# A change to a kernel

A Trainium2 kernel in raw Bass. Each change is traced through the code before it is run; then its result is given, and at the end why.

## The inputs

From the reference program:

~~~python
kernel_name = 'mk_conv_attn_hybrid_d2_conv_nchw128_r4_524494'
~~~

The reference program's inputs, by name, type and shape:

~~~text
x: float32 [8, 32, 16, 16]
L0_conv_w_off: float32 [18, 32, 3, 3]
L0_conv_b_off: float32 [18]
L0_conv_w_dcn: float32 [32, 32, 3, 3]
L1_attn_v_matrix: float32 [4, 8, 1, 32, 32]
L1_attn_q_matrix: float32 [4, 8, 1, 32, 32]
L1_ffn_gate_w: float32 [16, 32]
L1_ffn_gate_b: float32 [16]
L1_ffn_weight1: float32 [16, 33, 128]
L1_ffn_weight2: float32 [16, 129, 32]
~~~

## The kernel

This version passes the check below. Parts that the changes do not touch are left out, as marked.

~~~python
from contextlib import ExitStack
import numpy as np
import concourse.bass as bass
from concourse import mybir
F32 = mybir.dt.float32
ACT = mybir.ActivationFunctionType
ALU = mybir.AluOpType
AX = mybir.AxisListType
B, C, H, W = 8, 32, 16, 16
T = H * W
TAPS, KS = 9, 3
LAYERS, HEADS = 4, 8
E, HID, TOPK = 16, 128, 8
EPS = 1e-5
P = 128
GB = P // C
G = B // GB
PAIRS = GB // 2
BR = 4
BLOCKS = H // BR
BP = BR * W
UNITS = PAIRS * BLOCKS
WR = P // W
DENSE_ROWS = (0, WR)
LOCAL_ROWS = tuple(min(max(BR * j - 2, 0), H - WR) for j in range(BLOCKS))
NW = len(LOCAL_ROWS)
OC = 2 * TAPS
HATS = {"local": 4, "dense": 2}
RING = 3
def constants():
# ... lines 31 to 49 left out
    t["image_expert"] = np.tile(img[:, None] == np.arange(GB), (1, E))
# ... lines 51 to 56 left out
FIRST = ("identity", "pick_offsets")
def build(nc, ap):
# ... lines 59 to 61 left out
    with ExitStack() as ctx:
        def sb(name, shape):
            return ctx.enter_context(nc.sbuf_tensor(name, shape, F32))
        def sem(name):
            return ctx.enter_context(nc.semaphore(name))
        table = sb("table", [P, all_w])
        at = {}
        o = 0
        for n in list(FIRST) + [n for n in consts if n not in FIRST]:
            at[n] = table[:, o:o + consts[n].shape[1]]
            o += consts[n].shape[1]
        ident = at["identity"]
        same_image3 = at["same_image"].rearrange("p (b c) -> p b c", b=GB)
        x_in = [sb(f"x_in{g}", [P, T]) for g in range(G)]
        w_off = sb("w_off", [P, TAPS, GB * OC])
        b_off = sb("b_off", [P, 1])
        w_k47 = sb("w_k47", [P, 2, C])
        w_k8 = sb("w_k8", [P, P])
        q_t = sb("q_t", [P, LAYERS, HEADS * C])
        v_t = sb("v_t", [P, LAYERS, HEADS, C])
        v_d = sb("v_d", [P, LAYERS, HEADS, P])
        gate_w = sb("gate_w", [P, G, P])
        gate_b = sb("gate_b", [E, T])
# ... lines 85 to 100 left out
        is_near = ctx.enter_context(nc.sbuf_tensor("is_near", [1, 1], mybir.dt.int32))
        hat_y = sb("hat_y", [P, G, UNITS * TAPS * H])
        hat_x = sb("hat_x", [P, G, UNITS * TAPS * W])
        hats = sb("hats", [P, 2 * TAPS * T])
        wts = sb("wts", [P, 2, BLOCKS * TAPS * 2 * P])
        samp = sb("samp", [P, 2, 2, T])
        samp8 = sb("samp8", [P, T])
        x1 = [sb(f"x1_{g}", [P, T]) for g in range(G)]
        ln_sq = [sb(f"ln_sq{g}", [P, T]) for g in range(G)]
        ln_s = sb("ln_s", [P, 2, 7, G, 2 * GB])
        z_t = [[sb(f"z_t{n}_{g}", [P, 2, P]) for g in range(G)] for n in range(2)]
        z = [[sb(f"z{n}_{g}", [P, T]) for g in range(G)] for n in range(2)]
        gram = [sb(f"gram{g}", [P, P]) for g in range(G)]
        qg = [sb(f"qg{g}", [P, HEADS * C]) for g in range(G)]
        part = [sb(f"part{g}", [P, P]) for g in range(G)]
        step = [sb(f"step{g}", [P, P]) for g in range(G)]
        ga = [sb(f"ga{g}", [P, P]) for g in range(G)]
        x2 = [sb(f"x2_{g}", [P, T]) for g in range(G)]
        logit_r = sb("logit_r", [P, T])
        top = sb("top", [P, TOPK])
        neg_max = sb("neg_max", [P, 1])
        prob = sb("prob", [P, T])
        prob_s = sb("prob_s", [P, 2])
        chosen = sb("chosen", [P, T])
        route = sb("route", [P, T])
        route_t = sb("route_t", [P, 2, P])
        pool_d = sb("pool_d", [P, G, GB * E])
        pool_e = sb("pool_e", [P, E, B])
        hid = sb("hid", [P, P])
        ex_all = sb("ex_all", [P, 4, C])
        ex = sb("ex", [P, C])
        ex_d = sb("ex_d", [P, B, C])
        y = [sb(f"y{g}", [P, T]) for g in range(G)]
        bank = [ctx.enter_context(nc.psum_tensor(f"bank{i}", [P, 512], F32)) for i in range(8)]
        ring = bank[:RING]
        smp_ps = [bank[3], bank[4]]
        s8_ps = bank[5]
        conv_ps = bank[6]
        tok_ps = [bank[7], bank[6]]
        chain_ps = [bank[5], bank[4]]
        ch_ps = [bank[3], bank[2]]
        logit_ps = [bank[0], bank[1]]
        route_ps = [bank[1], bank[5]]
        pool_ps = [bank[4], bank[7]]
        warm_ps = bank[7]
        s = {n: sem(n) for n in (
            "x0_in", "x1_in", "tab0_in", "tab1_in", "woff_in", "wk_in", "qv_in", "ffn_in",
            "warm_set", "eps_set", "pad_set", "gn_var", "gn_std", "pad_done", "gn_done", "off_mm", "off_done", "gnt_mm",
            "gnt_done", "offt_mm", "offt_done", "dist_x", "abs_x", "hat_x", "dist_y", "abs_y", "hat_y", "near_n",
            "near_mm", "near_done", "vd_done", "prod", "tr_bank", "evac", "smp_mm", "smp0_done", "smp1_done",
            "s8_done", "conv_mm", "co_mm", "x1_done",
            "lg_mm", "top_done", "prob_done", "route_done", "rt_mm", "rt_done",
            "pl_mm", "pl_done", "sp_mm", "sp_done", "hid_mm", "hid_done", "ex_mm", "ex_done",
            "y_mm", "y_done", "out_done", "dve", "act")}
        for n in ("ln_mm", "ln_sq", "ln_var", "ln_std", "zt_done", "z_tr", "z_done", "gram_mm", "gram_done",
                  "qg_mm", "qg_done", "part_mm", "part_done", "step_mm", "step_done", "ga_mm", "ga_done",
                  "move_mm", "move_done", "next_mm", "att_mm", "x2_done"):
            s[n] = [sem(f"{n}{g}") for g in range(G)]
        block = ctx.enter_context(nc.Block())
        def windows(mode, j):
            return (j,) if mode == "local" else (0, NW - 1)
        def hats_of(mode, u):
            size = TAPS * P * len(windows(mode, 0))
            at_u = u % HATS[mode] * size
            return hats[:, at_u:at_u + size]
        def banks(mode, n, j):
            nw = len(windows(mode, 0))
            return n * TAPS * nw * BLOCKS // 4 + -(-TAPS * nw * (j + 1) // 4)
        PN = G * PAIRS
        U = PN * BLOCKS
        @block.sync
# ... lines 172 to 191 left out
        FFN_IN = 16 * 6
        PARTS = ((0, (0,)), (0, (1,)), (1, (0, 1)))
        def part_of(buf, k):
            g, pairs = PARTS[k]
            size = BLOCKS * TAPS * W
            return buf[:, g, pairs[0] * size:(pairs[-1] + 1) * size]
        def distance_x(eng, k):
            g, pairs = PARTS[k]
            n = len(pairs) * BLOCKS
            o = off_t[:, g, pairs[0] * BLOCKS * TAPS:(pairs[-1] + 1) * BLOCKS * TAPS, 1]
            eng.tensor_tensor(
                part_of(hat_x, k).rearrange("p (u n) -> p u n", u=n).rearrange("p u (k q) -> p u k q", k=TAPS),
                at["dx_base"].rearrange("p (k q) -> p k q", k=TAPS).unsqueeze(1).broadcast_to([P, n, TAPS, W]),
                o.rearrange("p (u k) -> p u k", k=TAPS).unsqueeze(3).broadcast_to([P, n, TAPS, W]),
                ALU.add).then_inc(s["dist_x"], 1)
        def distance_y(eng, k):
            g, pairs = PARTS[k]
            n = len(pairs)
            o = off_t[:, g, pairs[0] * BLOCKS * TAPS:(pairs[-1] + 1) * BLOCKS * TAPS, 0]
            eng.tensor_tensor(
                part_of(hat_y, k).rearrange("p (r n) -> p r n", r=n).rearrange("p r (u q) -> p r u q", q=H),
                at["dy_base"].rearrange("p (u q) -> p u q", q=H).unsqueeze(1).broadcast_to([P, n, BLOCKS * TAPS, H]),
                o.rearrange("p (r u) -> p r u", r=n).unsqueeze(3).broadcast_to([P, n, BLOCKS * TAPS, H]),
                ALU.add).then_inc(s["dist_y"], 1)
        @block.gpsimd
        def _(pool):
# ... lines 218 to 229 left out
            for l in range(LAYERS):
                pool.tensor_tensor(v_d[:, l].rearrange("p h (b c) -> p h b c", b=GB),
                                   v_t[:, l].unsqueeze(2).broadcast_to([P, HEADS, GB, C]),
                                   same_image3.unsqueeze(1).broadcast_to([P, HEADS, GB, C]),
                                   ALU.mult).then_inc(s["vd_done"], 1)
        @block.vector
        def _(dve):
            count = [0]
            def link(ins):
                count[0] += 1
                ins.then_inc(s["dve"], 1)
                dve.wait_ge(s["dve"], count[0])
            def newton(r, v, tmp, final, signal):
                link(dve.scalar_tensor_tensor(out=tmp, in0=r, scalar=-0.5, in1=r, op0=ALU.mult, op1=ALU.mult))
                link(dve.tensor_tensor(tmp, tmp, v, ALU.mult))
                ins = dve.scalar_tensor_tensor(out=final, in0=tmp, scalar=1.5, in1=r, op0=ALU.add, op1=ALU.mult)
                link(ins) if signal is None else ins.then_inc(signal, 1)
            def group_norm(g):
                dve.wait_ge(s["x0_in"] if g == 0 else s["x1_in"], 16)
                link(dve.bn_stats(gn_stats[:, g, :], x_in[g][:]))
                r = gn_r
# ... lines 251 to 257 left out
                dve.tensor_scalar(gn_pad[g][:, 1:H + 1, 1:W + 1], x_in[g][:].rearrange("p (h w) -> p h w", h=H),
                                  gn_mv[:, g, 0:1], r[:, g, 4:5], ALU.subtract, ALU.mult).then_inc(s["pad_done"], 1)
            def largest(g):
                dve.wait_ge(s["off_done"], g + 1)
                link(dve.tensor_reduce(near_max[:, g:g + 1], off[g][:], AX.X, ALU.max, apply_absolute_value=True))
            def count_near():
                dve.tensor_scalar(near_max[:], near_max[:], 1.0, 0.0, ALU.is_le, ALU.add,
                                  accum_out=near_n[:]).then_inc(s["near_n"], 1)
            def decide():
                dve.wait_ge(s["near_mm"], 1)
                dve.tensor_scalar(is_near[:], bank[6][0:1, 0:1], float(G * GB * TAPS), None,
                                  ALU.is_ge).then_inc(s["near_done"], 1)
            def hat(buf, k, absd, done):
                dve.wait_ge(s[absd], k + 1)
                d = part_of(buf, k)
                dve.tensor_scalar(d, d, 1.0, 1.0, ALU.min, ALU.subtract).then_inc(s[done], 1)
            def product(mode, u):
                nr, g, v = WR if mode == "local" else H, u // UNITS, u % UNITS
                if u in (0, BLOCKS, UNITS):
                    part = (0, BLOCKS, UNITS).index(u)
                    dve.wait_ge(s["hat_x"], part + 1)
                    dve.wait_ge(s["hat_y"], part + 1)
                old = u - HATS[mode]
                if old >= 0:
                    dve.wait_ge(s["tr_bank"], banks(mode, old // BLOCKS, old % BLOCKS))
                r0 = LOCAL_ROWS[v % BLOCKS] if mode == "local" else 0
                hy = hat_y[:, g, v * TAPS * H:(v + 1) * TAPS * H].rearrange("p (k q) -> p k q", k=TAPS)[:, :, r0:r0 + nr]
                hx = hat_x[:, g, v * TAPS * W:(v + 1) * TAPS * W].rearrange("p (k q) -> p k q", k=TAPS)
                out = hats_of(mode, u).rearrange("p (k m) -> p k m", k=TAPS).rearrange("p k (r q) -> p k r q", q=W)
                for taps in ((slice(0, 4), slice(4, TAPS)) if u == 0 else (slice(0, TAPS),)):
                    n = taps.stop - taps.start
                    dve.tensor_tensor(out[:, taps], hy[:, taps].unsqueeze(3).broadcast_to([P, n, nr, W]),
                                      hx[:, taps].unsqueeze(2).broadcast_to([P, n, nr, W]),
                                      ALU.mult).then_inc(s["prod"], 1)
            def sampled(n):
                dve.wait_ge(s["smp_mm"], n + 1)
                if n >= 1:
                    dve.wait_ge(s["conv_mm"], n)
                dve.tensor_copy(samp[:, 0].rearrange("p k t -> p (k t)"), smp_ps[0][:]).then_inc(s["smp0_done"], 1)
            def x1_sum(g):
                dve.wait_ge(s["co_mm"], g + 1)
                dve.tensor_tensor(x1[g][:], conv_ps[:, 0:T], x_in[g][:], ALU.add).then_inc(s["x1_done"], 1)
            def convolve(mode):
                for u in range(U):
                    product(mode, u)
                    n, j = divmod(u, BLOCKS)
                    if j == 2 and n >= 1:
                        sampled(n - 1)
                    if u == 2:
                        hat(hat_x, 1, "abs_x", "hat_x")
                    if u == 3:
                        hat(hat_y, 1, "abs_y", "hat_y")
                    if u == BLOCKS + 1:
                        hat(hat_x, 2, "abs_x", "hat_x")
                    if u == BLOCKS + 3:
                        hat(hat_y, 2, "abs_y", "hat_y")
                    if u == UNITS + 3:
                        x1_sum(0)
                    if u == UNITS + 6:
                        ln_variance(0, 0)
                    if u == UNITS + 7:
                        ln_scale(0, 0)
                gram_start(0)
                sampled(PN - 1)
                x1_sum(G - 1)
            seg = lambda a: a.rearrange("p (s c) -> p s c", c=C)
            def ln_variance(n, g):
                st = lambda k: ln_s[:, n, k, g, :]
                dve.wait_ge(s["ln_sq"][g], n + 1)
                dve.tensor_reduce(st(1), seg(ln_sq[g][:]), AX.X, ALU.add).then_inc(s["ln_var"][g], 1)
            def ln_scale(n, g):
                st = lambda k: ln_s[:, n, k, g, :]
                dve.wait_ge(s["ln_var"][g], n + 1)
                link(dve.tensor_scalar(st(2), st(1), 1.0 / C, EPS, ALU.mult, ALU.add))
                dve.wait_ge(s["ln_std"][g], n + 1)
                link(dve.reciprocal(st(4), st(3)))
                newton(st(4), st(2), st(5), st(6), None)
                dve.tensor_tensor(seg(z_t[n][g][:].rearrange("p h q -> p (h q)")), seg(tok_ps[g][:, 0:T]),
                                  st(6).unsqueeze(2).broadcast_to([P, 2 * GB, C]), ALU.mult).then_inc(s["zt_done"][g], 1)
            def gram_start(g):
                dve.wait_ge(s["gram_mm"][g], 1)
                dve.tensor_tensor(gram[g][:], tok_ps[g][:, 0:P], at["same_image"], ALU.mult).then_inc(s["gram_done"][g], 1)
            def chain_part(l, g):
                dve.wait_ge(s["part_mm"][g], l + 1)
                dve.scalar_tensor_tensor(out=part[g][:], in0=chain_ps[g][:, 0:P], scalar=1.0 / (T * HEADS),
                                         in1=at["first_identity"], op0=ALU.mult, op1=ALU.add).then_inc(s["part_done"][g], 1)
            def chain_step(l, g):
                dve.wait_ge(s["step_mm"][g], l + 1)
                dve.tensor_tensor(step[g][:], chain_ps[g][:, P:2 * P], at["same_image"],
                                  ALU.mult).then_inc(s["step_done"][g], 1)
            def chain_next(l, g):
                dve.wait_ge(s["next_mm"][g], l + 1)
                dve.tensor_copy(gram[g][:], chain_ps[g][:, 3 * P:4 * P]).then_inc(s["gram_done"][g], 1)
            def x2_sum(g):
                dve.wait_ge(s["att_mm"][g], 1)
                dve.tensor_tensor(x2[g][:], ch_ps[g][:, 0:T], x1[g][:], ALU.add).then_inc(s["x2_done"][g], 1)
            def experts():
                logit = logit_ps[0][:, 0:T]
                dve.wait_ge(s["lg_mm"], 1)
                dve.max(top[:], logit).then_inc(s["top_done"], 1)
                dve.wait_ge(s["top_done"], 1)
                dve.tensor_scalar(neg_max[:], top[:, 0:1], -1.0, None, ALU.mult).then_inc(s["top_done"], 1)
                link(dve.match_replace(logit_r[:], top[:], logit, -3.0e38))
                link(dve.tensor_tensor(chosen[:], logit, logit_r[:], ALU.not_equal))
                dve.wait_ge(s["prob_done"], 1)
                link(dve.reciprocal(prob_s[:, 1:2], prob_s[:, 0:1]))
                for h in range(2):
                    q = slice(h * P, (h + 1) * P)
                    dve.scalar_tensor_tensor(out=route[:, q], in0=prob[:, q], scalar=prob_s[:, 1:2], in1=chosen[:, q],
                                             op0=ALU.mult, op1=ALU.mult).then_inc(s["route_done"], 1)
                for g in range(G):
                    dve.wait_ge(s["pl_mm"], g + 1)
                    dve.tensor_tensor(pool_d[:, g], pool_ps[g][:, 0:GB * E], at["image_expert"],
                                      ALU.mult).then_inc(s["pl_done"], 1)
                dve.wait_ge(s["sp_mm"], 1)
                dve.tensor_tensor(pool_e[:].rearrange("p e (g b) -> p g e b", g=G),
                                  bank[5][:, 0:P].rearrange("p (g n) -> p g n", g=G)
                                  .rearrange("p g (e b) -> p g e b", e=E),
                                  at["quarter_expert"].unsqueeze(1).unsqueeze(3).broadcast_to([P, G, E, GB]),
                                  ALU.mult).then_inc(s["sp_done"], 1)
                dve.wait_ge(s["ex_mm"], 1)
                link(dve.tensor_tensor(ex_all[:], bank[7][:, 0:P].rearrange("p (e o) -> p e o", e=4),
                                       at["own_expert"].unsqueeze(2).broadcast_to([P, 4, C]), ALU.mult))
                link(dve.tensor_reduce(ex[:], ex_all[:].rearrange("p e o -> p o e"), AX.X, ALU.add))
                for g in range(G):
                    b = slice(g * GB, (g + 1) * GB)
                    dve.tensor_tensor(ex_d[:, b], ex[:].unsqueeze(1).broadcast_to([P, GB, C]),
                                      at["own_image"][:, b].unsqueeze(2).broadcast_to([P, GB, C]),
                                      ALU.mult).then_inc(s["ex_done"], 1)
                for g in range(G):
                    dve.wait_ge(s["y_mm"], g + 1)
# ... lines 389 to 398 left out
            hat(hat_x, 0, "abs_x", "hat_x")
            hat(hat_y, 0, "abs_y", "hat_y")
            largest(1)
            count_near()
            decide()
            dve.wait_ge(s["near_done"], 1)
            near_flag = dve.value_load(is_near[0:1, 0:1], min_val=0, max_val=1)
            links = count[0]
            with dve.If(near_flag):
                convolve("local")
            count[0] = links
            with dve.Else():
                convolve("dense")
            chain_part(0, 0)
            chain_step(0, 0)
            ln_variance(0, 1)
            ln_scale(0, 1)
            gram_start(1)
            chain_part(1, 0)
            for l in range(1, LAYERS):
                chain_step(l, 0)
                chain_part(l - 1, 1)
                if l == LAYERS - 1:
                    x2_sum(0)
                chain_step(l - 1, 1)
                chain_next(l - 1, 1)
                if l < LAYERS - 1:
                    chain_part(l + 1, 0)
            ln_variance(1, 0)
            ln_scale(1, 0)
            chain_part(LAYERS - 1, 1)
            chain_step(LAYERS - 1, 1)
            x2_sum(1)
            ln_variance(1, 1)
            ln_scale(1, 1)
            dve.wait_ge(s["ffn_in"], FFN_IN)
            experts()
        @block.scalar
        def _(act):
            act.dma_start(w_off[:], ap["w_off"]).then_inc(s["woff_in"], 16)
            act.wait_ge(s["eps_set"], 1)
            act.activation(prob[:, 0:1], eps[:, 0:1], ACT.Sqrt).then_inc(s["act"], 1)
            def group_norm(g):
                act.wait_ge(s["gn_var"], g + 1)
                act.activation(gn_r[:, g, 1:2], gn_mv[:, g, 1:2], ACT.Sqrt, bias=eps[:, 0:1]).then_inc(s["gn_std"], 1)
            def contiguous(g):
                act.wait_ge(s["pad_done"], g + 1)
                act.copy(gn[g][:].rearrange("p (h w) -> p h w", h=H),
                         gn_pad[g][:, 1:H + 1, 1:W + 1]).then_inc(s["gn_done"], 1)
            def offsets(g):
                act.wait_ge(s["off_mm"], g + 1)
                if g == 0:
                    act.wait_ge(s["woff_in"], 32)
                act.activation(off[g][:], bank[g][0:GB * OC, 0:T], ACT.Identity,
                               bias=b_off[0:GB * OC, 0:1]).then_inc(s["off_done"], 1)
            def windows_t(g):
                act.wait_ge(s["gnt_mm"], g + 1)
                act.copy(gn_t[g][:].rearrange("p w q -> p (w q)"), bank[2 + g][:]).then_inc(s["gnt_done"], 1)
            def magnitude(buf, k, dist, absd):
                act.wait_ge(s[dist], k + 1)
                d = part_of(buf, k)
                act.activation(d, d, ACT.Abs).then_inc(s[absd], 1)
            def sampled(n):
                act.wait_ge(s["smp_mm"], n + 1)
                if n >= 1:
                    act.wait_ge(s["conv_mm"], n)
                act.copy(samp[:, 1].rearrange("p k t -> p (k t)"), smp_ps[1][:]).then_inc(s["smp1_done"], 1)
                g, pr = divmod(n, PAIRS)
                if pr == PAIRS - 1:
                    if g:
                        act.wait_ge(s["co_mm"], g)
                    act.copy(samp8[:], s8_ps[:, 0:T]).then_inc(s["s8_done"], 1)
            def convolve(mode):
                nw = len(windows(mode, 0))
                per = TAPS * BLOCKS * nw // 4
                for n in range(PN):
                    if n >= 2:
                        act.wait_ge(s["smp_mm"], n - 1)
                    for i in range(per):
                        if n >= 1 and i == 2 * TAPS * nw // 4:
                            sampled(n - 1)
                        if n == PN - 1 and i == TAPS * nw // 4:
                            ln_square(0, 0)
                        if n == PN - 1 and i == 3 * TAPS * nw // 4:
                            ln_root(0, 0)
                        if n == 0 and i == 3 * TAPS * nw // 4:
                            magnitude(hat_x, 2, "dist_x", "abs_x")
                        if n == 1 and i == 2 * TAPS * nw // 4:
                            magnitude(hat_y, 2, "dist_y", "abs_y")
                        f = n * per + i
                        act.wait_ge(s["tr_bank"], f + 1)
                        act.copy(wts[:, n % 2, 512 * i:512 * i + 512], ring[f % RING][:]).then_inc(s["evac"], 1)
                sampled(PN - 1)
            def ln_square(n, g):
                act.wait_ge(s["ln_mm"][g], n + 1)
                act.activation(ln_sq[g][:], tok_ps[g][:, 0:T], ACT.Square).then_inc(s["ln_sq"][g], 1)
            def ln_root(n, g):
                act.wait_ge(s["ln_var"][g], n + 1)
                act.activation(ln_s[:, n, 3, g, :], ln_s[:, n, 1, g, :], ACT.Sqrt, bias=eps[:, 0:1],
                               scale=1.0 / C).then_inc(s["ln_std"][g], 1)
            def z_copy(n, g):
                act.wait_ge(s["z_tr"][g], n + 1)
                act.copy(z[n][g][:], (ch_ps, tok_ps)[n][g][:, 0:T]).then_inc(s["z_done"][g], 1)
            def chain_heads(l, g):
                act.wait_ge(s["qg_mm"][g], l + 1)
                act.copy(qg[g][:], tok_ps[g][:, 0:HEADS * C]).then_inc(s["qg_done"][g], 1)
            def chain_gram(l, g):
                act.wait_ge(s["ga_mm"][g], l + 1)
                act.copy(ga[g][:], chain_ps[g][:, 2 * P:3 * P]).then_inc(s["ga_done"][g], 1)
            def chain_next(l, g):
                act.wait_ge(s["next_mm"][g], l + 1)
                act.copy(gram[g][:], chain_ps[g][:, 3 * P:4 * P]).then_inc(s["gram_done"][g], 1)
            def chain_move(l, g):
                act.wait_ge(s["move_mm"][g], l + 1)
                act.copy(z[0][g][:], ch_ps[g][:, 0:T]).then_inc(s["move_done"][g], 1)
            for g in range(G):
                group_norm(g)
            for g in range(G):
                contiguous(g)
            offsets(0)
            magnitude(hat_x, 0, "dist_x", "abs_x")
            magnitude(hat_y, 0, "dist_y", "abs_y")
            offsets(1)
            windows_t(0)
            windows_t(1)
            magnitude(hat_x, 1, "dist_x", "abs_x")
            magnitude(hat_y, 1, "dist_y", "abs_y")
            act.wait_ge(s["offt_mm"], 2)
            act.copy(off_t[:, 1].rearrange("p u a -> p (u a)"), bank[5][:, 0:UNITS * OC]).then_inc(s["offt_done"], 1)
            act.wait_ge(s["near_done"], 1)
            near_flag = act.value_load(is_near[0:1, 0:1], min_val=0, max_val=1)
            with act.If(near_flag):
                convolve("local")
            with act.Else():
                convolve("dense")
            chain_heads(0, 0)
            z_copy(0, 0)
            ln_square(0, 1)
            chain_gram(0, 0)
            ln_root(0, 1)
            chain_next(0, 0)
            chain_move(0, 0)
            chain_heads(1, 0)
            z_copy(0, 1)
            for l in range(1, LAYERS):
                chain_heads(l - 1, 1)
                if l < LAYERS - 1:
                    chain_gram(l, 0)
                    chain_next(l, 0)
                chain_gram(l - 1, 1)
                if l < LAYERS - 1:
                    chain_move(l, 0)
                    chain_heads(l + 1, 0)
                    chain_move(l - 1, 1)
            ln_square(1, 0)
            ln_root(1, 0)
            chain_heads(LAYERS - 1, 1)
            chain_move(LAYERS - 2, 1)
            z_copy(1, 0)
            ln_square(1, 1)
            ln_root(1, 1)
            act.wait_ge(s["act"], 1)
            act.activation(prob[:, 0:1], eps[:, 0:1], ACT.Exp).then_inc(s["act"], 1)
            z_copy(1, 1)
            act.wait_ge(s["ffn_in"], FFN_IN)
            act.wait_ge(s["lg_mm"], 2)
            act.wait_ge(s["top_done"], 2)
            act.wait_ge(s["act"], 2)
            act.activation(prob[:], logit_ps[1][:, 0:T], ACT.Exp, bias=neg_max[:, 0:1],
                           accum_out=prob_s[:, 0:1]).then_inc(s["prob_done"], 1)
            for h in range(2):
                act.wait_ge(s["rt_mm"], h + 1)
                act.copy(route_t[:, h, :], route_ps[h][:, 0:P]).then_inc(s["rt_done"], 1)
            act.wait_ge(s["hid_mm"], 1)
            act.activation(hid[:], bank[6][:, 0:P], ACT.Gelu).then_inc(s["hid_done"], 1)
        @block.tensor
        def _(pe):
            def keep_busy(n):
                pe.wait_ge(s["warm_set"], 1)
                for _ in range(n):
                    pe.matmul(warm_ps[:, 0:T], warm[:, 0:P], warm[:], start=True, stop=True)
            def fill(n, out):
                for _ in range(n):
                    pe.matmul(out[:, 0:P // 2], warm[:, 0:P], warm[:, 0:P // 2], start=True, stop=True)
            def offsets(g, taps):
                pe.wait_ge(s["pad_done"], g + 1)
                if g == 0:
                    pe.wait_ge(s["woff_in"], 32)
                for t in taps:
                    dy, dx = divmod(t, KS)
                    mm = pe.matmul(bank[g][0:GB * OC, 0:T], w_off[:, t, :], gn_pad[g][:, dy:dy + H, dx:dx + W],
                                   start=(t == 0), stop=(t == TAPS - 1))
                if t == TAPS - 1:
                    mm.then_inc(s["off_mm"], 1)
            def windows_t(g):
                pe.wait_ge(s["gn_done"], g + 1)
                for w, r in enumerate(LOCAL_ROWS):
                    mm = pe.transpose(bank[2 + g][:, w * P:(w + 1) * P], gn[g][:, r * W:(r + WR) * W], ident)
                mm.then_inc(s["gnt_mm"], 1)
            def offsets_t(g):
                pe.wait_ge(s["off_done"], g + 1)
                if g == 0:
                    pe.wait_ge(s["tab0_in"], 16)
                out = bank[4 + g][:, 0:UNITS * OC].rearrange("p (r j c) -> p r j c", r=PAIRS, j=BLOCKS)
                pick = at["pick_offsets"][0:GB * OC].rearrange("p (r i c) -> p r i c", r=PAIRS, i=2)
                for j in range(BLOCKS):
                    for i in range(2):
                        mm = pe.matmul(out[i * BP:(i + 1) * BP, :, j, :], off[g][:, j * BP:(j + 1) * BP],
                                       pick[:, :, i, :], start=True, stop=True)
                mm.then_inc(s["offt_mm"], 1)
            def count_near():
                pe.wait_ge(s["tab1_in"], 16)
                pe.wait_ge(s["near_n"], 1)
                pe.matmul(bank[6][0:1, 0:1], near_n[:], at["row_channels"][0:GB * OC, :], start=True,
                          stop=True).then_inc(s["near_mm"], 1)
            def transposes(mode, u, half):
                n, j = divmod(u, BLOCKS)
                nw = len(windows(mode, 0))
                per = TAPS * BLOCKS * nw // 4
                pe.wait_ge(s["prod"], half + 1 if u == 0 else u + 2)
                for i in (range(4 * nw), range(4 * nw, TAPS * nw))[half]:
                    slot = j * TAPS * nw + i
# ... lines 621 to 650 left out
            def contract(n):
                g, pr = divmod(n, PAIRS)
                if n == 0:
                    pe.wait_ge(s["wk_in"], 32)
                if pr == 0 and g:
                    pe.wait_ge(s["x1_done"], g)
                pe.wait_ge(s["smp0_done"], n + 1)
                pe.wait_ge(s["smp1_done"], n + 1)
                for k in range(2):
                    for i in range(2):
                        b = 2 * pr + i
                        mm = pe.matmul(conv_ps[b * C:(b + 1) * C, 0:T], w_k47[:, k, :], samp[:, i, k, :],
                                       start=(k == 0), stop=False, tile_position=(0, b * C), skip_group_check=True)
                mm.then_inc(s["conv_mm"], 1)
                if pr == PAIRS - 1:
                    pe.wait_ge(s["s8_done"], g + 1)
                    pe.matmul(conv_ps[:, 0:T], w_k8[:], samp8[:], start=False, stop=True,
                              skip_group_check=True).then_inc(s["co_mm"], 1)
            def convolve(mode):
                pe.wait_ge(s["gnt_done"], G)
                for u in range(U):
                    transposes(mode, u, 0)
                    transposes(mode, u, 1)
                    if u > BLOCKS and u % BLOCKS == 2:
                        contract(u // BLOCKS - 1)
                    if u >= 2:
                        sample(mode, u - 2, 0)
                        sample(mode, u - 2, 1)
                    if u == UNITS + 3:
                        center(0, 0)
                for u in range(U - 2, U):
                    for i in range(2):
                        sample(mode, u, i)
                    if u == U - 2:
                        gram_start(0)
                pe.wait_ge(s["qv_in"], 32)
                chain_heads(0, 0)
                contract(PN - 1)
            def center(n, g):
                src = (x1, x2)[n]
                if n == 0:
                    pe.wait_ge(s["x1_done"], g + 1)
                else:
                    pe.wait_ge(s["x2_done"][g], 1)
                for h in range(2):
                    mm = pe.matmul(tok_ps[g][:, h * P:(h + 1) * P], src[g][:, h * P:(h + 1) * P], at["center"],
                                   start=True, stop=True)
                mm.then_inc(s["ln_mm"][g], 1)
            def gram_start(g):
                pe.wait_ge(s["zt_done"][g], 1)
                for h in range(2):
                    mm = pe.matmul(tok_ps[g][:, 0:P], z_t[0][g][:, h, :], z_t[0][g][:, h, :], start=(h == 0), stop=(h == 1))
                mm.then_inc(s["gram_mm"][g], 1)
            def z_back(n, g):
                pe.wait_ge(s["zt_done"][g], n + 1)
                for h in range(2):
                    mm = pe.transpose((ch_ps, tok_ps)[n][g][:, h * P:(h + 1) * P], z_t[n][g][:, h, :], ident)
                mm.then_inc(s["z_tr"][g], 1)
            def chain_heads(l, g):
                pe.wait_ge(s["gram_done"][g], l + 1)
                pe.matmul(tok_ps[g][:, 0:HEADS * C], gram[g][:], q_t[:, l, :], start=True, stop=True).then_inc(s["qg_mm"][g], 1)
            def chain_part(l, g):
                pe.wait_ge(s["qg_done"][g], l + 1)
                pe.wait_ge(s["vd_done"], l + 1)
                for k in range(HEADS // 4):
                    for r in range(4):
                        h = 4 * k + r
                        mm = pe.matmul(chain_ps[g][r * C:(r + 1) * C, 0:P], qg[g][:, h * C:(h + 1) * C], v_d[:, l, h, :],
                                       start=(k == 0), stop=(k == HEADS // 4 - 1), tile_position=(0, r * C),
                                       skip_group_check=True)
                mm.then_inc(s["part_mm"][g], 1)
            def chain_step(l, g):
                pe.wait_ge(s["part_done"][g], l + 1)
                pe.matmul(chain_ps[g][:, P:2 * P], at["spread"], part[g][:], start=True, stop=True).then_inc(s["step_mm"][g], 1)
            def chain_gram(l, g):
                pe.wait_ge(s["step_done"][g], l + 1)
                pe.matmul(chain_ps[g][:, 2 * P:3 * P], gram[g][:], step[g][:], start=True,
                          stop=True).then_inc(s["ga_mm"][g], 1)
            def chain_move(l, g, half):
                if l:
                    pe.wait_ge(s["move_done"][g], l)
                else:
                    pe.wait_ge(s["z_done"][g], 1)
                q = slice(half * P, (half + 1) * P)
                mm = pe.matmul(ch_ps[g][:, q], step[g][:], z[0][g][:, q], start=True, stop=True)
                if half == 1:
                    mm.then_inc(s["move_mm"][g], 1)
            def chain_next(l, g):
                pe.wait_ge(s["ga_done"][g], l + 1)
                pe.matmul(chain_ps[g][:, 3 * P:4 * P], step[g][:], ga[g][:], start=True, stop=True).then_inc(s["next_mm"][g], 1)
            def attend(g):
                pe.wait_ge(s["step_done"][g], LAYERS)
                pe.wait_ge(s["move_done"][g], LAYERS - 1)
                pe.matmul(ch_ps[g][:, 0:T], step[g][:], z[0][g][:], start=True, stop=True).then_inc(s["att_mm"][g], 1)
            def gate_start():
                pe.wait_ge(s["ffn_in"], FFN_IN)
                pe.wait_ge(s["z_done"][0], 2)
                for m in range(2):
                    pe.matmul(logit_ps[m][:, 0:T], at["expert_columns"][0:E, :], gate_b[:], start=True, stop=False)
                    pe.matmul(logit_ps[m][:, 0:T], gate_w[:, 0, :], z[1][0][:], start=False, stop=False)
            def experts():
                pe.wait_ge(s["z_done"][1], 2)
                for m in range(2):
                    pe.matmul(logit_ps[m][:, 0:T], gate_w[:, 1, :], z[1][1][:], start=False,
                              stop=True).then_inc(s["lg_mm"], 1)
                fill(8, bank[3])
                for h in range(2):
                    pe.wait_ge(s["route_done"], h + 1)
                    pe.transpose(route_ps[h][:, 0:P], route[:, h * P:(h + 1) * P], ident).then_inc(s["rt_mm"], 1)
                pe.matmul(bank[6][:, 0:P], b1[:], at["expert_columns"][0:E, :], start=True, stop=False,
                          skip_group_check=True)
                fill(2, bank[0])
                for h in range(2):
                    pe.wait_ge(s["rt_done"], h + 1)
                    for g in range(G):
# ... lines 766 to 768 left out
                        if h == 1:
                            mm.then_inc(s["pl_mm"], 1)
                fill(2, bank[0])
                pe.wait_ge(s["pl_done"], G)
                pe.matmul(bank[5][:, 0:P], at["spread"], pool_d[:].rearrange("p g q -> p (g q)"), start=True,
                          stop=True).then_inc(s["sp_mm"], 1)
                fill(3, bank[0])
                pe.wait_ge(s["sp_done"], 1)
                for j in range(E // 4):
                    mm = pe.matmul(bank[6][:, 4 * B * j:4 * B * (j + 1)], w1[:, j, :],
                                   pool_e[:, 4 * j:4 * j + 4, :].rearrange("p e i -> p (e i)"), start=False,
                                   stop=(j == E // 4 - 1), skip_group_check=True)
                mm.then_inc(s["hid_mm"], 1)
                pe.matmul(bank[7][:, 0:P], at["expert_columns"][0:E, :], b2[:].rearrange("e j o -> e (j o)"),
                          start=True, stop=False, skip_group_check=True)
                pe.wait_ge(s["hid_done"], 1)
                for q in range(4):
                    mm = pe.matmul(bank[7][q * 4 * B:(q + 1) * 4 * B, 0:P], hid[:, q * 4 * B:(q + 1) * 4 * B],
                                   w2[:, 4 * q:4 * q + 4, :].rearrange("p e o -> p (e o)"), start=False, stop=True,
                                   tile_position=(0, q * 4 * B), skip_group_check=True)
                mm.then_inc(s["ex_mm"], 1)
                fill(4, bank[0])
                for g in range(G):
                    pe.wait_ge(s["ex_done"], g + 1)
                    pe.wait_ge(s["x2_done"][g], 1)
                    pe.matmul(ch_ps[g][:, 0:T], ex_d[:, g * GB:(g + 1) * GB, :].rearrange("p b o -> p (b o)"), route[:],
                              start=True, stop=True).then_inc(s["y_mm"], 1)
            keep_busy(5)
            offsets(0, range(TAPS))
# ... lines 798 to 805 left out
            pe.wait_ge(s["near_done"], 1)
            near_flag = pe.value_load(is_near[0:1, 0:1], min_val=0, max_val=1)
            with pe.If(near_flag):
                convolve("local")
            with pe.Else():
                convolve("dense")
            z_back(0, 0)
            chain_part(0, 0)
            center(0, 1)
            chain_step(0, 0)
            chain_gram(0, 0)
            chain_move(0, 0, 0)
            chain_next(0, 0)
            chain_move(0, 0, 1)
            chain_heads(1, 0)
            fill(2, bank[1])
            gram_start(1)
            chain_part(1, 0)
            z_back(0, 1)
            for l in range(1, LAYERS):
                chain_heads(l - 1, 1)
                chain_step(l, 0)
                chain_part(l - 1, 1)
                if l < LAYERS - 1:
                    chain_gram(l, 0)
                    chain_move(l, 0, 0)
                else:
                    attend(0)
                chain_step(l - 1, 1)
                if l < LAYERS - 1:
                    chain_next(l, 0)
                    chain_move(l, 0, 1)
                chain_gram(l - 1, 1)
                if l < LAYERS - 1:
                    chain_heads(l + 1, 0)
                else:
                    center(1, 0)
                chain_next(l - 1, 1)
                if l < LAYERS - 1:
                    chain_move(l - 1, 1, 0)
                    chain_part(l + 1, 0)
                    chain_move(l - 1, 1, 1)
            chain_heads(LAYERS - 1, 1)
            chain_move(LAYERS - 2, 1, 0)
            chain_move(LAYERS - 2, 1, 1)
            chain_part(LAYERS - 1, 1)
            z_back(1, 0)
            chain_step(LAYERS - 1, 1)
            fill(2, bank[1])
            attend(1)
            center(1, 1)
            gate_start()
            fill(1, bank[3])
            z_back(1, 1)
            experts()
def kernel(x, L0_conv_w_off, L0_conv_b_off, L0_conv_w_dcn, L1_attn_v_matrix, L1_attn_q_matrix,
           L1_ffn_gate_w, L1_ffn_gate_b, L1_ffn_weight1, L1_ffn_weight2):
    import concourse.bacc as bacc
    from concourse.bass_utils import run_bass_kernel_spmd
    f = np.float32
    consts = constants()
    names = list(FIRST) + [n for n in consts if n not in FIRST]
    a = {"table": np.concatenate([consts[n] for n in names], axis=1)}
    a["x"] = np.asarray(x).reshape(G, P, T)
# ... lines 870 to 875 left out
    a["b_off"][:GB * OC, 0] = np.tile(np.asarray(L0_conv_b_off), GB)
# ... lines 877 to 881 left out
    a["w_k8"] = w8.reshape(P, P)
    q = np.asarray(L1_attn_q_matrix)[:, :, 0].transpose(3, 0, 1, 2).reshape(C, LAYERS, HEADS * C)
    a["q_t"] = np.tile(q, (GB, 1, 1))
    v = np.asarray(L1_attn_v_matrix)[:, :, 0].transpose(3, 0, 1, 2)
    a["v_t"] = np.tile(v, (GB, 1, 1, 1))
# ... lines 887 to 898 left out
    ap = {n: nc.dram_tensor("in_" + n, v.shape, F32, kind="ExternalInput").ap() for n, v in a.items()}
    ap["out"] = nc.dram_tensor("out", (G, P, T), F32, kind="ExternalOutput").ap()
# ... lines 901 to 904 left out
~~~

## The check

Each version is built for the chip and then run in the instruction-level simulator with its race detector on. The run must end, and the outputs must be finite and agree with the reference within bounds. A version can fail by a data race, a semaphore race, a deadlock, NaN or inf, wrong values, a read of memory that it has not written, or a refusal by the build. The simulator fills memory that was never written with NaN and refuses most reads of bytes that still belong to an earlier tile. The race detector takes semaphore waits and drains, with what follows from them, as order. Queue order serves between TensorE's matmuls and transposes, except in the row-tile case below; on another engine it does not order a compute instruction's write after an earlier compute instruction's read, whatever the distance. It also counts as data races, when nothing orders them, two engines on one PSUM bank and 32-partition quadrant, reads included; two matmuls from different row tiles of one tiling mode into one bank and quadrant; and two Pool instructions in which different Q7 cores both read or both write the same 16 partitions, the cores being counted from each operand's start partition. A wait on an engine's compute instruction covers its earlier compute instructions. Most reads of SBUF or PSUM bytes last written under another tensor's name are refused, padding included.

## Change 1, to the kernel above

~~~diff
--- before.py
+++ after.py
@@ -115,6 +115,7 @@
         part = [sb(f"part{g}", [P, P]) for g in range(G)]
         step = [sb(f"step{g}", [P, P]) for g in range(G)]
         ga = [sb(f"ga{g}", [P, P]) for g in range(G)]
+        gram_r = [sb(f"gram_r{g}", [P, P]) for g in range(G)]
         x2 = [sb(f"x2_{g}", [P, T]) for g in range(G)]
         logit_r = sb("logit_r", [P, T])
         top = sb("top", [P, TOPK])
@@ -142,6 +143,7 @@
         logit_ps = [bank[0], bank[1]]
         route_ps = [bank[1], bank[5]]
         pool_ps = [bank[4], bank[7]]
+        rep_ps = [bank[0], bank[1]]
         warm_ps = bank[7]
         s = {n: sem(n) for n in (
             "x0_in", "x1_in", "tab0_in", "tab1_in", "woff_in", "wk_in", "qv_in", "ffn_in",
@@ -153,7 +155,7 @@
             "pl_mm", "pl_done", "sp_mm", "sp_done", "hid_mm", "hid_done", "ex_mm", "ex_done",
             "y_mm", "y_done", "out_done", "dve", "act")}
         for n in ("ln_mm", "ln_sq", "ln_var", "ln_std", "zt_done", "z_tr", "z_done", "gram_mm", "gram_done",
-                  "qg_mm", "qg_done", "part_mm", "part_done", "step_mm", "step_done", "ga_mm", "ga_done",
+                  "qg_mm", "qg_done", "part_mm", "part_done", "rep_mm", "rep_done", "step_mm", "step_done", "ga_mm", "ga_done",
                   "move_mm", "move_done", "next_mm", "att_mm", "x2_done"):
             s[n] = [sem(f"{n}{g}") for g in range(G)]
         block = ctx.enter_context(nc.Block())
@@ -345,9 +347,13 @@
                 dve.wait_ge(s["step_mm"][g], l + 1)
                 dve.tensor_tensor(step[g][:], chain_ps[g][:, P:2 * P], at["same_image"],
                                   ALU.mult).then_inc(s["step_done"][g], 1)
+            def chain_gram(l, g):
+                dve.wait_ge(s["ga_mm"][g], l + 1)
+                dve.tensor_tensor(ga[g][:], rep_ps[g][:, P:2 * P], at["same_image"],
+                                  ALU.mult).then_inc(s["ga_done"][g], 1)
             def chain_next(l, g):
                 dve.wait_ge(s["next_mm"][g], l + 1)
-                dve.tensor_copy(gram[g][:], chain_ps[g][:, 3 * P:4 * P]).then_inc(s["gram_done"][g], 1)
+                dve.tensor_copy(gram[g][:], chain_ps[g][:, 2 * P:3 * P]).then_inc(s["gram_done"][g], 1)
             def x2_sum(g):
                 dve.wait_ge(s["att_mm"][g], 1)
                 dve.tensor_tensor(x2[g][:], ch_ps[g][:, 0:T], x1[g][:], ALU.add).then_inc(s["x2_done"][g], 1)
@@ -411,16 +417,20 @@
                 convolve("dense")
             chain_part(0, 0)
             chain_step(0, 0)
+            chain_gram(0, 0)
             ln_variance(0, 1)
             ln_scale(0, 1)
             gram_start(1)
             chain_part(1, 0)
             for l in range(1, LAYERS):
                 chain_step(l, 0)
+                if l < LAYERS - 1:
+                    chain_gram(l, 0)
                 chain_part(l - 1, 1)
                 if l == LAYERS - 1:
                     x2_sum(0)
                 chain_step(l - 1, 1)
+                chain_gram(l - 1, 1)
                 chain_next(l - 1, 1)
                 if l < LAYERS - 1:
                     chain_part(l + 1, 0)
@@ -502,12 +512,12 @@
             def chain_heads(l, g):
                 act.wait_ge(s["qg_mm"][g], l + 1)
                 act.copy(qg[g][:], tok_ps[g][:, 0:HEADS * C]).then_inc(s["qg_done"][g], 1)
-            def chain_gram(l, g):
-                act.wait_ge(s["ga_mm"][g], l + 1)
-                act.copy(ga[g][:], chain_ps[g][:, 2 * P:3 * P]).then_inc(s["ga_done"][g], 1)
+            def chain_repeat(l, g):
+                act.wait_ge(s["rep_mm"][g], l + 1)
+                act.copy(gram_r[g][:], rep_ps[g][:, 0:P]).then_inc(s["rep_done"][g], 1)
             def chain_next(l, g):
                 act.wait_ge(s["next_mm"][g], l + 1)
-                act.copy(gram[g][:], chain_ps[g][:, 3 * P:4 * P]).then_inc(s["gram_done"][g], 1)
+                act.copy(gram[g][:], chain_ps[g][:, 2 * P:3 * P]).then_inc(s["gram_done"][g], 1)
             def chain_move(l, g):
                 act.wait_ge(s["move_mm"][g], l + 1)
                 act.copy(z[0][g][:], ch_ps[g][:, 0:T]).then_inc(s["move_done"][g], 1)
@@ -532,24 +542,27 @@
             with act.Else():
                 convolve("dense")
             chain_heads(0, 0)
+            chain_repeat(0, 0)
             z_copy(0, 0)
             ln_square(0, 1)
-            chain_gram(0, 0)
             ln_root(0, 1)
             chain_next(0, 0)
             chain_move(0, 0)
             chain_heads(1, 0)
+            chain_repeat(1, 0)
             z_copy(0, 1)
             for l in range(1, LAYERS):
                 chain_heads(l - 1, 1)
+                chain_repeat(l - 1, 1)
                 if l < LAYERS - 1:
-                    chain_gram(l, 0)
                     chain_next(l, 0)
-                chain_gram(l - 1, 1)
+                if l >= 2:
+                    chain_move(l - 2, 1)
                 if l < LAYERS - 1:
                     chain_move(l, 0)
                     chain_heads(l + 1, 0)
-                    chain_move(l - 1, 1)
+                if l + 1 < LAYERS - 1:
+                    chain_repeat(l + 1, 0)
             ln_square(1, 0)
             ln_root(1, 0)
             chain_heads(LAYERS - 1, 1)
@@ -685,6 +698,7 @@
                         gram_start(0)
                 pe.wait_ge(s["qv_in"], 32)
                 chain_heads(0, 0)
+                chain_repeat(0, 0)
                 contract(PN - 1)
             def center(n, g):
                 src = (x1, x2)[n]
@@ -722,11 +736,14 @@
             def chain_step(l, g):
                 pe.wait_ge(s["part_done"][g], l + 1)
                 pe.matmul(chain_ps[g][:, P:2 * P], at["spread"], part[g][:], start=True, stop=True).then_inc(s["step_mm"][g], 1)
+            def chain_repeat(l, g):
+                pe.matmul(rep_ps[g][:, 0:P], at["spread"], gram[g][:], start=True, stop=True).then_inc(s["rep_mm"][g], 1)
             def chain_gram(l, g):
-                pe.wait_ge(s["step_done"][g], l + 1)
-                pe.matmul(chain_ps[g][:, 2 * P:3 * P], gram[g][:], step[g][:], start=True,
+                pe.wait_ge(s["rep_done"][g], l + 1)
+                pe.matmul(rep_ps[g][:, P:2 * P], gram_r[g][:], part[g][:], start=True,
                           stop=True).then_inc(s["ga_mm"][g], 1)
             def chain_move(l, g, half):
+                pe.wait_ge(s["step_done"][g], l + 1)
                 if l:
                     pe.wait_ge(s["move_done"][g], l)
                 else:
@@ -736,8 +753,9 @@
                 if half == 1:
                     mm.then_inc(s["move_mm"][g], 1)
             def chain_next(l, g):
+                pe.wait_ge(s["step_done"][g], l + 1)
                 pe.wait_ge(s["ga_done"][g], l + 1)
-                pe.matmul(chain_ps[g][:, 3 * P:4 * P], step[g][:], ga[g][:], start=True, stop=True).then_inc(s["next_mm"][g], 1)
+                pe.matmul(chain_ps[g][:, 2 * P:3 * P], step[g][:], ga[g][:], start=True, stop=True).then_inc(s["next_mm"][g], 1)
             def attend(g):
                 pe.wait_ge(s["step_done"][g], LAYERS)
                 pe.wait_ge(s["move_done"][g], LAYERS - 1)
@@ -818,40 +836,46 @@
             chain_next(0, 0)
             chain_move(0, 0, 1)
             chain_heads(1, 0)
-            fill(2, bank[1])
+            chain_repeat(1, 0)
+            fill(1, bank[1])
             gram_start(1)
             chain_part(1, 0)
             z_back(0, 1)
             for l in range(1, LAYERS):
                 chain_heads(l - 1, 1)
+                chain_repeat(l - 1, 1)
                 chain_step(l, 0)
+                if l < LAYERS - 1:
+                    chain_gram(l, 0)
+                if l >= 2:
+                    chain_move(l - 2, 1, 0)
                 chain_part(l - 1, 1)
                 if l < LAYERS - 1:
-                    chain_gram(l, 0)
+                    chain_next(l, 0)
                     chain_move(l, 0, 0)
                 else:
                     attend(0)
+                if l >= 2:
+                    chain_move(l - 2, 1, 1)
                 chain_step(l - 1, 1)
-                if l < LAYERS - 1:
-                    chain_next(l, 0)
-                    chain_move(l, 0, 1)
                 chain_gram(l - 1, 1)
                 if l < LAYERS - 1:
+                    chain_move(l, 0, 1)
                     chain_heads(l + 1, 0)
-                else:
+                if l + 1 < LAYERS - 1:
+                    chain_repeat(l + 1, 0)
+                if l == LAYERS - 1:
                     center(1, 0)
                 chain_next(l - 1, 1)
                 if l < LAYERS - 1:
-                    chain_move(l - 1, 1, 0)
                     chain_part(l + 1, 0)
-                    chain_move(l - 1, 1, 1)
             chain_heads(LAYERS - 1, 1)
             chain_move(LAYERS - 2, 1, 0)
             chain_move(LAYERS - 2, 1, 1)
             chain_part(LAYERS - 1, 1)
             z_back(1, 0)
             chain_step(LAYERS - 1, 1)
-            fill(2, bank[1])
+            fill(2, bank[0])
             attend(1)
             center(1, 1)
             gate_start()
~~~

### Trace

1. Hunks in order.
- New SBUF `gram_r[g]`, [128,128] fp32, 1 KiB per partition in total.
- `rep_ps = [bank[0], bank[1]]`. These banks are also `ring[0..1]`, `logit_ps` and `fill` targets.
- New semaphores `rep_mm`, `rep_done`, two each.
- DVE gains `chain_gram` (reads `rep_ps[g][:, P:2P]`, writes `ga`). `chain_next` reads `chain_ps` columns 2P:3P.
- The DVE order gains `chain_gram` after each `chain_step`.
- ACT loses `chain_gram` and gains `chain_repeat` (reads `rep_ps[g][:, 0:P]`, writes `gram_r`).
- The ACT order is reshuffled, and `chain_move(.,1)` comes later.
- PE `chain_repeat(0, 0)` is added inside `convolve`.
- PE `chain_gram` waits on `rep_done` instead of `step_done` and writes `rep_ps`. `chain_move` and `chain_next` wait on `step_done`.
- The PE order is reshuffled, and the fills change.

2. Counts and legality. ACT `chain_move(.,1)` runs for l-2 = 0 and 1, then `LAYERS - 2` = 2 in the tail: three, as `attend(1)` needs. PE matches this: (0,1), (1,1), (2,1). `chain_repeat` runs on both engines for g=0 with 0, 1, 2 and for g=1 with 0, 1, 2. `chain_gram` runs for the same pairs on PE and DVE. DVE `chain_gram` has one PSUM input, and the matmul outputs of PE `chain_repeat`, `chain_gram` and `chain_next` are each 128 columns inside one bank. `gram_r` is written by ACT before PE reads it (`rep_done >= l+1`).

3. Does `chain_repeat(0, 0)` overwrite bank 0 while ACT still evacuates the ring? In local mode `per` = 9, PN = 4 and the last f is 35, so bank 0 is last read at f = 33. In dense mode `per` = 18, the last f is 71 and bank 0 is last read at f = 69. PE `sample(mode, U-1, i)` precedes the new matmul, but `sample` is left out, so its waits on `evac` cannot be confirmed.

4. Banks 0 and 1 in the chain.
- PE `chain_gram(l,g)` writes after `rep_done >= l+1`, so the ACT read is finished.
- DVE reads after `ga_mm`.
- The next PE write `chain_repeat(l+1,0)` follows PE `chain_next(l,0)`, which waits `ga_done >= l+1`.
- For g=1, `chain_repeat(l,1)` follows `chain_next(l-1,1)` likewise.
- `fill(1, bank[1])` precedes `chain_repeat(0,1)` on the PE queue. The Trainium skill, TensorE page, states that matmuls start and end in program order.
- `fill(2, bank[0])` follows `chain_next(2,0)`, which waits `ga_done[0] >= 3`.
- `gate_start` writes bank 1 after `chain_next(2,1)`, which waits `ga_done[1] >= 3`.
These banks are ordered.

5. `gram`, `gram_r`, `ga`, `part`.
- PE `chain_repeat` has no wait of its own, but it directly follows `chain_heads`, which waits `gram_done >= l+1`.
- `gram` is rewritten after `next_mm`, a later PE instruction.
- ACT rewrites `gram_r` after `rep_mm >= l+2`, which is later than PE `chain_gram(l)`.
- DVE rewrites `ga` after `ga_mm >= l+2`, which is later than PE `chain_next(l)`.
- `part` is read by PE `chain_gram` after `chain_step`'s `part_done` wait, and rewritten after the next `part_mm`.
Each pair has its semaphore.

6. `chain_ps` banks 5 and 4. PE `chain_next` writes after `step_done >= l+1`, so the DVE read in `chain_step` is over. The next `chain_part` follows `chain_heads`, which waits on the `gram_done` posted by the `chain_next` copy. No two engines meet on these banks.

7. `step[1]` with the delayed move. PE at l=2 runs `chain_move(0,1,0)`, `chain_move(0,1,1)`, then `chain_step(1,1)`. DVE rewrites `step[1]` only after `step_mm[1] >= 2`. So the move still reads layer 0's step. At l=3 the same holds for (1,1) before `chain_step(2,1)`, and in the tail for (2,1) before `chain_step(3,1)`. The values are those of the right layer.

8. `ch_ps[0]` = bank 3. ACT `z_copy(0,0)` reads it and posts `z_done[0]`. PE `chain_move(0,0,.)` waits `z_done >= 1`, and later moves wait `move_done >= l`. `attend(0)` waits `move_done >= 3`. ACT gives `move_done[0]` at (0,0), (1,0), (2,0), which makes three. Ordered.

9. `tok_ps[1]` = bank 6 = `conv_ps`, `tok_ps[0]` = bank 7. `center(1,0)` overwrites bank 7 after `chain_part(3,0)` waited `qg_done[0] >= 4`. PE `chain_heads(l,1)` follows `chain_part(l-1,1)`, which waited on the ACT copy. These waits are unchanged in kind.

10. Is there a wait cycle? Trip l=1:
- PE `chain_heads(0,1)` needs DVE `gram_start(1)`.
- PE `chain_step(1,0)` needs DVE `chain_part(1,0)`, which needs PE `chain_part(1,0)`, issued earlier.
- PE `chain_gram(1,0)` needs ACT `chain_repeat(1,0)`, available.
- PE `chain_part(0,1)` needs ACT `chain_heads(0,1)`, behind `z_copy(0,1)`, which needs `z_back(0,1)`, issued earlier.
- PE `chain_next(1,0)` needs DVE step and gram (1,0), available.
- PE `chain_step(0,1)` needs DVE `chain_part(0,1)`, available.
- PE `chain_gram(0,1)` needs ACT `chain_repeat(0,1)`, available.
- PE `chain_heads(2,0)` needs ACT `chain_next(1,0)`.
- PE `chain_part(2,0)` needs ACT `chain_heads(2,0)`, behind `chain_move(1,0)`, whose `move_mm[0] >= 2` was posted earlier.
Trip l=2: ACT `chain_move(0,1)` needs PE `chain_move(0,1,1)`, which depends on `move_done[0] >= 2` and ACT `chain_heads(1,1)`, both earlier on ACT. Trip l=3: `attend(0)` needs ACT `chain_move(2,0)` from trip 2. DVE `x2_sum(0)` follows `chain_part(2,1)`, whose matmul precedes `attend(0)`. ACT tail `ln_square(1,0)` needs `center(1,0)`, which needs `x2_sum(0)`. Prologue: PE `center(0,1)` precedes `chain_step(0,0)`, so ACT `ln_square(0,1)` proceeds; DVE `chain_gram(0,0)` needs `rep_done[0] >= 1`, posted before `z_copy(0,0)`. ACT `ln_root(0,1)` then follows DVE `ln_variance(0,1)`. No cycle appears.

11. Values. Old: `step = mask * (spread^T part)` and `ga = gram^T step`. New: `gram_r = spread^T gram` and `ga = mask * (gram_r^T part) = mask * (gram^T spread part)`. If `spread` is symmetric, this is `mask * (gram^T S)` with S the unmasked step. For block-diagonal `gram`, entry [(b,c),(b',c')] sums `gram[(b,k),(b,c)] * S[(b,k),(b',c')]`, and the mask keeps b = b', which equals the old `ga`. `gram` starts masked, and `step^T ga` of block-diagonal factors stays block-diagonal. The use of `spread` to sum four row groups into every block suggests equality modulo C, which is symmetric, but `constants` is left out.

12. `z[0][1]` and bank 2. Bank 2 is read by `z_copy(0,1)`, and the move waits `z_done[1] >= 1`. ACT rewrites `z[0][1]` after `move_mm`, posted on half 1, which covers half 0. `attend(1)` waits `move_done[1] >= 3`. Ordered.

13. Forecast. No printed line shows a race, cycle or wrong operand. The riskiest new access is `chain_repeat(0, 0)` into bank 0 after the ring. Its order against the ACT evacuation would come from the waits in `sample`, which are left out; the later accesses to that bank close on `pe.wait_ge(s["rep_done"][g], l + 1)` and `pe.wait_ge(s["ga_done"][g], l + 1)`. The symmetry of `spread` is a second unseen point. The version is expected to pass.

Verdict before the run: it passes the check (chance of passing: 82 in 100).

### Result

The version passed the check.

## Why change 1 passed

A near version failed with a data race:

~~~text
PsumBankConflict: PSUM bank conflict (core 0): DVE READ(bank5) and the earlier PE WRITE(bank5) both use PSUM bank 5, partitions 0-31, and nothing orders them: the earlier instruction is PE instruction #391 and engine DVE is only synchronized with PE instructions through #390.
Prior Instruction I-2171 :  PE Matmult wait:S[rep_done0]>=1 out=[dt.float32@bank5_set+256:[[512, 128], [1, 128]]] in=[dt.float32@part0_set:[[128, 128], [1, 128]], dt.float32@gram_r0_set:[[128, 128], [1, 128]]] start_tensor_calc=True stop_tensor_calc=True tile_size=(128, 128) tile_position=(0, 0)  update:S[ga_mm0]++1
[cut]
~~~

From that version to this one:

~~~diff
--- before.py
+++ after.py
@@ -350,9 +350,9 @@
             def chain_gram(l, g):
                 dve.wait_ge(s["ga_mm"][g], l + 1)
-                dve.tensor_tensor(ga[g][:], chain_ps[g][:, 2 * P:3 * P], at["same_image"],
+                dve.tensor_tensor(ga[g][:], rep_ps[g][:, P:2 * P], at["same_image"],
                                   ALU.mult).then_inc(s["ga_done"][g], 1)
             def chain_next(l, g):
                 dve.wait_ge(s["next_mm"][g], l + 1)
-                dve.tensor_copy(gram[g][:], chain_ps[g][:, 3 * P:4 * P]).then_inc(s["gram_done"][g], 1)
+                dve.tensor_copy(gram[g][:], chain_ps[g][:, 2 * P:3 * P]).then_inc(s["gram_done"][g], 1)
             def x2_sum(g):
                 dve.wait_ge(s["att_mm"][g], 1)
@@ -518,5 +518,5 @@
             def chain_next(l, g):
                 act.wait_ge(s["next_mm"][g], l + 1)
-                act.copy(gram[g][:], chain_ps[g][:, 3 * P:4 * P]).then_inc(s["gram_done"][g], 1)
+                act.copy(gram[g][:], chain_ps[g][:, 2 * P:3 * P]).then_inc(s["gram_done"][g], 1)
             def chain_move(l, g):
                 act.wait_ge(s["move_mm"][g], l + 1)
@@ -741,5 +741,5 @@
             def chain_gram(l, g):
                 pe.wait_ge(s["rep_done"][g], l + 1)
-                pe.matmul(chain_ps[g][:, 2 * P:3 * P], gram_r[g][:], part[g][:], start=True,
+                pe.matmul(rep_ps[g][:, P:2 * P], gram_r[g][:], part[g][:], start=True,
                           stop=True).then_inc(s["ga_mm"][g], 1)
             def chain_move(l, g, half):
@@ -756,5 +756,5 @@
                 pe.wait_ge(s["step_done"][g], l + 1)
                 pe.wait_ge(s["ga_done"][g], l + 1)
-                pe.matmul(chain_ps[g][:, 3 * P:4 * P], step[g][:], ga[g][:], start=True, stop=True).then_inc(s["next_mm"][g], 1)
+                pe.matmul(chain_ps[g][:, 2 * P:3 * P], step[g][:], ga[g][:], start=True, stop=True).then_inc(s["next_mm"][g], 1)
             def attend(g):
                 pe.wait_ge(s["step_done"][g], LAYERS)
~~~

The weak point was the removal of `pe.wait_ge(s["step_done"][g], l + 1)` from PE `chain_gram`. In the kernel before the change, that wait kept the matmul into `chain_ps[g][:, 2 * P:3 * P]` away from DVE `chain_step`, which reads `chain_ps[g][:, P:2 * P]` after only `step_mm`.

The deciding rule, from the check and from the Trainium skill, PSUM page: two engines on one bank and quadrant collide even at disjoint columns.

The near version dropped the wait but kept the output in `chain_ps`. The message names I-2171, with `wait:S[rep_done0]>=1`, output `bank5_set+256` and update `ga_mm0`: PE `chain_gram(0, 0)`. The DVE reader is not printed; the code leaves only `chain_step(0, 0)`. DVE reads up to `chain_part(0, 0)` are covered by the `part_done` wait in PE `chain_step(0, 0)`, and reads from DVE `chain_gram(0, 0)` on come after `ga_mm`.

Here `pe.matmul(rep_ps[g][:, P:2 * P], gram_r[g][:], part[g][:], ...)` moves that write to banks 0 and 1. There `rep_done` puts it after ACT's read, and DVE reads the matching `rep_ps[g][:, P:2 * P]` after `ga_mm`. The next PE write into `chain_ps`, `chain_next`, carries the added `pe.wait_ge(s["step_done"][g], l + 1)`. Neither version was run on a chip.

The trace in hindsight. One line of step 1 is false: DVE `chain_gram` follows six of the eight `chain_step` calls, not each, since layer 3 has none; step 2 counts it correctly. Steps 4 and 6 decided it: step 4 ordered the moved `chain_gram` output on banks 0 and 1 through `rep_done` and `ga_done`, and step 6 ordered `chain_next` on banks 5 and 4 through `step_done`. Step 13 ranked `chain_repeat(0, 0)` riskiest and did not name the bank move as what replaces the dropped `step_done` wait, the place the near version broke. Step 3 left the order on bank 0 open because `sample` is left out, and step 11 rested on a guess about `spread` in the left-out `constants`. The pass settles the `spread` doubt for these inputs, and the bank 0 doubt for the branch of `near_flag` that ran; which branch is not printed.

To carry over. When a wait is removed from a matmul so that it starts earlier, list every VectorE or ScalarE access to the output's PSUM bank and quadrant that this wait used to cover, whatever the columns. Check that each is now in another bank or behind another semaphore.
